# A change to a kernel

A Trainium2 kernel in raw Bass. Each change is traced through the code before it is run; then its result is given, and at the end why.

## The inputs

From the reference program:

~~~python
kernel_name = 'mk_macaron_d2_jaxref_r8_5182d2'
~~~

The reference program's inputs, by name, type and shape:

~~~text
L0_attn_hidden_states: float32 [2, 1024, 256]
L0_attn_Wq: float32 [256, 256]
L0_attn_Wk: float32 [256, 256]
L0_attn_Wv: float32 [256, 256]
L0_attn_Wo: float32 [256, 256]
L0_ffn_proj1: float32 [1024, 256]
L0_ffn_proj1_bias: float32 [1024]
L0_ffn_proj2: float32 [256, 1024]
L0_ffn_proj2_bias: float32 [256]
L0_ffn_gate_w: float32 [256, 8]
L1_attn_Wq: float32 [2048, 256]
L1_attn_Wk: float32 [512, 256]
L1_attn_Wv: float32 [512, 256]
L1_attn_Wo: float32 [256, 2048]
L1_attn_bo: float32 [256]
L1_ffn_W1: float32 [6, 1024, 256]
L1_ffn_B1: float32 [6, 1024]
L1_ffn_W2: float32 [6, 256, 1024]
L1_ffn_B2: float32 [6, 256]
L1_ffn_LN_G: float32 [5, 256]
L1_ffn_LN_B: float32 [5, 256]
~~~

## The kernel

This version passes the check below. Parts that the changes do not touch are left out, as marked.

~~~python
from contextlib import ExitStack
import concourse.bass as bass
import numpy as np
from concourse import mybir
from concourse.alu_op_type import AluOpType as ALU
PART = 128
BATCH, SEQ, DIM = 2, 1024, 256
TOKENS = BATCH * SEQ
HIDDEN = 1024
BLOCKS = 6
CHUNK = 512
CHUNKS = TOKENS // CHUNK
TILES = TOKENS // PART
TPC = CHUNK // PART
KD = DIM // PART
# ... lines 16 to 21 left out
GROUP = 4
GROUPS = BATCH * HEADS // GROUP
QT = SEQ // PART
# ... lines 25 to 42 left out
SECOND_ROT = 6 * KD * HIDDEN - (V_ROWS + QT * DIM + 2 * CHUNK)
# ... lines 44 to 47 left out
def build(nc, a):
# ... lines 49 to 52 left out
    with ctx:
        def sb(name, shape, dt=f32, stack=ctx):
            return stack.enter_context(nc.sbuf_tensor(name, shape, dt))
        def sem(name):
            return ctx.enter_context(nc.semaphore(name))
# ... lines 58 to 62 left out
        xTf = sb("xTf", [PART, KD, CHUNK])
# ... lines 64 to 75 left out
        negmax = sb("negmax", [PART, 2, QT])
        rowsum = sb("rowsum", [PART, 2, QT])
        rowinv = sb("rowinv", [PART, 2, QT])
# ... lines 79 to 92 left out
        v_sb = sb("v_sb", [PART, 2, QT, HD1], f32r, att)
# ... lines 94 to 103 left out
        nmT = sb("nmT", [GROUP * QT, 2, 2, PART], f32r, att)
# ... lines 105 to 109 left out
        ctx_n = sb("ctx_n", [PART, QT, DIM], f32, att)
# ... lines 111 to 125 left out
        ps = ctx.enter_context(nc.psum_tensor("ps", [PART, 8, CHUNK], f32))
        HPS, YPS, TPS = 0, 4, 6
        y_ps = ps[:, YPS:YPS + 2, :].rearrange("p b (t e) -> p (b t) e", e=DIM)
# ... lines 129 to 180 left out
        exp_done = sem("exp_done")
# ... lines 182 to 189 left out
        misc_high = sem("misc_high")
        misc_free = sem("misc_free")
# ... lines 192 to 214 left out
        def walk(p, engine, step):
            def at(blk, c, par, kind):
                return p.g0 + CHUNKS * blk + c, p.s0 + CHUNKS * blk + c, c, blk, par, kind
            def block_steps(blk, par, kind, before):
# ... lines 219 to 221 left out
                elif p.k == 2:
# ... lines 223 to 246 left out
        def wait(e, semaphore, v):
            if positive(v):
                e.wait_ge(semaphore, v)
        def wait_apart(e, *waits):
# ... lines 251 to 254 left out
            for semaphore, v in waits:
                wait(e, semaphore, v)
        def pe_transpose_chunk(pe, s):
            pe.wait_ge(xn_ready, s + 1)
            wait(pe, aff_done, s)
            for k in range(KD):
                for t in range(TPC):
                    last = nc.tensor.transpose(ps[:, TPS + k, t * PART:(t + 1) * PART],
                                               xn[:, t, k * PART:(k + 1) * PART], ident[:])
            last.then_inc(tr_ready, 1)
        def pe_step(pe, p, at, prev):
# ... lines 266 to 272 left out
            def mm1(j):
                wait(pe, gelu_done, HT * g + j + 1 - 4)
                first = True
                for wp, xp in PARTS:
                    for k in range(KD):
                        last = nc.tensor.matmul(
                            ps[:, HPS + j % 4, :],
                            w[par][:, wp, 0, k * HIDDEN + j * PART:k * HIDDEN + (j + 1) * PART],
                            xT[:, xp, k, bass.ds(c * CHUNK, CHUNK)], start=first,
                            stop=(wp, xp) == (0, 0) and k == KD - 1)
                        first = False
                last.then_inc(hid_ready, 1)
            for j in range(HT):
# ... lines 286 to 290 left out
                elif prev is not None:
# ... lines 292 to 298 left out
        def pe_second(pe, at, j):
            g, s, c, blk, par, kind = at
            pe.wait_ge(low_done, HT * g + j + 1)
            for t in range(TPC):
                if j == 0 and t % 2 == 0:
                    wait(pe, y_free, 2 * g - 1 + t // 2)
                for n, (hp, wp) in enumerate(PARTS):
                    last = nc.tensor.matmul(
                        y_ps[:, t, :], hid[:, hp, j % 4, t * PART:(t + 1) * PART],
                        w[par][:, wp, 1, j * DIM:(j + 1) * DIM],
                        start=j == 0 and n == 0 and t % 2 == 0, stop=j == HT - 1 and n == 2,
                        skip_group_check=True)
# ... lines 311 to 320 left out
        def act_affine(act, s, c, row):
            wait_apart(act, (tr_ready, s + 1),
                       (xT_ready, s))
            for k in range(KD):
                last = nc.scalar.activation(xTf[:, k, :], ps[:, TPS + k, :], ACT.Identity,
# ... lines 326 to 329 left out
            nc.scalar.activation(xT[:, 0, :, bass.ds(c * CHUNK, CHUNK)], xTf[:], ACT.Copy)\
                .then_inc(xTh_done, 1)
        def act_step(act, p, at, prev):
            g, s, c, blk, par, kind = at
            def gelu(j):
                wait_apart(act, (hid_ready, HT * g + j + 1),
                           (low_done, HT * g + j + 1 - 4))
                nc.scalar.activation(gel[:, j % 4, :], ps[:, HPS + j % 4, :], ACT.Gelu,
                                     bias=b1[:, bass.ds((p.tab + blk) * HT + j, 1)]).then_inc(gelu_done, 1)
            def high(j):
                act.wait_ge(gelu_done, HT * g + j + 1)
                wait(act, mm2_done, HT * g + j + 1 - 4)
                nc.scalar.activation(hid[:, 0, j % 4, :], gel[:, j % 4, :], ACT.Copy).then_inc(round_done, 1)
# ... lines 343 to 375 left out
        def dve_norm(dve, s, c, inner, xb_made, before, chunks=1, early=False):
# ... lines 377 to 386 left out
            def src(t):
                return rb[:, t, :] if inner else x[:, bass.ds(c * TPC + t, 1), :]
            def statistics():
                for t in range(tiles):
                    last = nc.vector.bn_stats(stats[:, t, :], src(t))
# ... lines 392 to 407 left out
            def apply(chunk):
                assert n[0] == NORM_LINKS
                if not early:
                    wait(dve, tr_ready, s + chunk)
                elif chunk:
                    dve.wait_ge(misc_ready, uses(GROUPS - 1, "n", chunk, 2 * chunk - 1) + 1)
                if not isinstance(xb_made, int) or xb_made > 0:
                    wait(dve, xb_ready, xb_made + chunk)
                for t in range(TPC):
                    at = chunk * TPC + t
                    last = nc.vector.tensor_scalar(xn[:, t, :], src(at), mv[:, at, 0:1], rstd[:, at:at + 1],
                                                   ALU.subtract, ALU.mult)
                last.then_inc(xn_early if early else xn_ready, 1)
            return [statistics, variance, newton, newton, newton] + [lambda k=k: apply(k) for k in range(chunks)]
        def dve_low_input(dve, s, c):
            dve.wait_ge(xTh_done, s + 1)
            chunk = bass.ds(c * CHUNK, CHUNK)
            nc.vector.tensor_tensor(xT[:, 1, :, chunk], xTf[:], xT[:, 0, :, chunk].bitcast(f32),
                                    ALU.subtract).then_inc(xT_ready, 1)
        def dve_step(dve, p, at, prev):
            g, s, c, blk, par, kind = at
            def low(j):
                dve.wait_ge(round_done, HT * g + j + 1)
                nc.vector.tensor_tensor(hid[:, 1, j % 4, :], gel[:, j % 4, :],
                                        hid[:, 0, j % 4, :].bitcast(f32), ALU.subtract).then_inc(low_done, 1)
# ... lines 433 to 510 left out
        def entry_high(act, p, quarters=range(4)):
            act.wait_ge(w_loaded, 16 * (p.n0 + 1))
            for q in quarters:
                nc.scalar.activation(quarter(w[p.n0 % 2][:, 0], q), quarter(entry_raw(p), q), ACT.Copy)\
                    .then_inc(w_high, 1)
        def entry_low(e, engine, p, quarters):
            for q in quarters:
                e.wait_ge(w_high, 4 * p.n0 + q + 1)
                engine.tensor_tensor(quarter(w[p.n0 % 2][:, 1], q), quarter(entry_raw(p), q),
                                     quarter(w[p.n0 % 2][:, 0], q).bitcast(f32), ALU.subtract).then_inc(w_split, 1)
# ... lines 521 to 524 left out
        def act_split(act, p, at):
# ... lines 526 to 528 left out
            nc.scalar.activation(w_flat[1 - par][0][:, cols], wraw_flat[:, cols], ACT.Copy).then_inc(w_high, 1)
        def dve_split(dve, p, at):
# ... lines 531 to 533 left out
            nc.vector.tensor_tensor(w_flat[1 - par][1][:, cols], wraw_flat[:, cols],
                                    w_flat[1 - par][0][:, cols].bitcast(f32), ALU.subtract).then_inc(w_split, 1)
        def pool_post(pool, p, at):
# ... lines 537 to 539 left out
            elif p.l1 and kind == "inner":
# ... lines 541 to 554 left out
        S_PS, AV_PS, MISC_PS = 0, 6, 7
# ... lines 556 to 588 left out
        def which_group(i1):
            return 1 if not isinstance(i1, int) or 0 < i1 < GROUPS - 1 else 2 * (i1 > 0)
# ... lines 591 to 593 left out
        def uses(i1, item, h, n):
            group = i1 + h // GROUP
            return A1_MISC * group + USES[which_group(group)][item, h % GROUP, n]
        def score_banks(qt):
            return (S_PS + qt, 1) if qt < 4 else (S_PS + 2 * (qt % 2), 2)
        def score_view(qt):
            bank, n = score_banks(qt)
            return ps[:, bank:bank + n, :].rearrange("p b n -> p (b n)")[:, 0:(qt + 1) * PART]
        def p_rows(qt):
            whole, at = (p_lo, P_AT(qt)) if qt < 4 else (p_hi, P_AT(qt) - P_AT(4))
            return whole[:, at:at + (qt + 1) * PART]
        BANK_USED = {0: -1, 1: -1, 2: 0, 3: 0, 4: 2, 5: 4, 6: 5, 7: 6}
        def key_tile(m):
            qc, kt = (0, m) if m < 4 else (1, m - 4)
            return qc, kt, max(0, kt - 4 * qc)
        def attention(e, engine, items):
            def run(i1, *span):
                group = [items(e, i1 + over) for over in (-1, 0, 1)]
                ahead = opening_items(e, engine) if isinstance(i1, int) and i1 == 0 else {}
                for item, head, n in in_order(engine, *span):
                    for part in ahead.pop((item, head, n), ()):
                        part()
                    group[head // GROUP + 1][item](head % GROUP, n)
                assert not ahead
            run(0, range(-1, GROUP), 0, 2 * GROUP)
            with e.Fori(1, GROUPS - 1) as i1:
                run(i1, range(GROUP), -1, 2 * GROUP)
            group = [items(e, GROUPS - 1 + over) for over in (-1, 0)]
            closing = closing_items(e, engine)
            for item, head, n in in_order(engine, range(GROUP + 1), -1, GROUP, 0):
                for at in [at for at in closing if at == (item, head, n)]:
                    closing.pop(at)()
                group[head // GROUP + 1][item](head % GROUP, n)
            assert not closing
        def opening_items(e, engine):
            p, at = phase(2), tail(phase(2))
            g, s, c = at[:3]
            if engine == "pe":
                def turned():
                    e.wait_ge(misc_free, uses(0, "w", 0, 1) + 1)
                    pe_transpose_chunk(e, s)
                return {("k", 0, 0): [lambda: pe_second(e, at, HT - 3), lambda: e.wait_ge(aff_done, s)],
                        ("k", 0, 1): [lambda: pe_second(e, at, HT - 2)],
                        ("v", 0, 0): [lambda: pe_second(e, at, HT - 1)],
                        ("t", 0, 0): [lambda: e.wait_ge(y_free, 2 * g + 2)],
                        ("s", 0, 6): [turned],
                        ("m", 0, 0): [lambda: e.wait_ge(aff_done, s + 1)]}
            if engine == "act":
                return {("exp", 0, 6): [lambda: act_affine(e, s, c, 0)]}
            norm = dve_norm(e, s, c, False, xb_before(p, at), s - p.s0 + p.norms0)
            return {("v", 0, 0): [lambda: dve_take(e, p, at)], ("v", 0, 1): norm[:1], ("q", 0, 1): norm[1:2],
                    ("max", 0, 0): norm[2:3], ("max", 0, 1): norm[3:4], ("max", 0, 2): norm[4:5],
                    ("max", 0, 3): norm[5:], ("max", 0, 7): [lambda: dve_low_input(e, s, c)]}
        def closing_items(e, engine):
            p = phase(3)
            if engine == "act":
                return {("high", 3, 10): lambda: entry_high(e, p, (0, 1))}
            if engine == "dve":
                norm = dve_early_norm(e, p)
                def begin():
                    e.wait_ge(misc_free, A1_MISC * (GROUPS - 2))
                    norm[0]()
# ... lines 656 to 661 stand in the diff
            at = {"k": 0, "v": 1, "q": 2 + h, "o": 6 + h}[which] * DIM
            if which == "o":
                return w_o1[:, part, h * DIM:(h + 1) * DIM]
            return w_kvq[:, part, at + k * HD1:at + (k + 1) * HD1]
        A1_PIECE = {"k": 0, "v": 1, "q": 2, "o": 6}
        def pe_att(pe, i1):
            i, b, g = group_of(i1)
            def scores(h, qt):
                u, width = GROUP * i + h, (qt + 1) * PART
                wait(pe, exp_done, QT * u + BANK_USED[qt])
                if qt == 0:
                    pe.wait_ge(misc_free, uses(i1, "q", h, 1) + 1)
                base = score_banks(qt)[0]
                for bank in range((width + CHUNK - 1) // CHUNK):
                    n = min(CHUNK, width - bank * CHUNK)
                    dst = ps[:, base + bank, 0:n]
                    q, k = slice(qt * PART, (qt + 1) * PART), slice(bank * CHUNK, bank * CHUNK + n)
                    diagonal = bank == qt // 4
                    for x3, (qp, kp) in enumerate(PARTS):
                        last = nc.tensor.matmul(dst, q_sb[:, h % 2, qp, q], k_sb[:, kp, k],
                                                start=x3 == 0, stop=x3 == 2 and not diagonal)
                    if diagonal:
                        last = nc.tensor.matmul(ps[:, base + bank, n - PART:n], ident_b[:], mask_b[:],
                                                start=False, stop=True)
                last.then_inc(s_ready, 1)
            def transpose(h, m):
                u, (qc, kt, q0) = GROUP * i + h, key_tile(m)
                if kt == 0:
                    pe.wait_ge(exp_done, QT * u + 4 * qc + 4)
                wait(pe, pt_low, 12 * u + m - 1)
                for qi in range(q0, TPC):
                    last = nc.tensor.transpose(ps[:, T_BANKS[m % 2], qi * PART:(qi + 1) * PART],
                                               p_rows(4 * qc + qi)[:, kt * PART:(kt + 1) * PART], ident[:])
                last.then_inc(pt_ready, 1)
            def product(h, m):
                u, (qc, kt, q0) = GROUP * i + h, key_tile(m)
                if h == 0 and m in (0, 8):
                    pe.wait_ge(misc_free, uses(i1, "w", 0, m // 8) + 1)
                pe.wait_ge(pt_low, 12 * u + m + 1)
                if kt == 0:
                    wait(pe, ctx_low, 2 * u + qc)
                cols = slice(q0 * PART, CHUNK)
                for n, (vp, pp) in enumerate(PARTS):
                    last = nc.tensor.matmul(ps[:, AV_PS, cols], v_sb[:, vp, kt, :], pT[:, pp, m % PT_SLOTS, cols],
                                            start=kt == 0 and n == 0, stop=kt == 3 + 4 * qc and n == 2)
                last.then_inc(av_done, 1)
# ... lines 708 to 718 stand in the diff
                last.then_inc(misc_ready, 1)
            def transpose_early(h, n):
                c, k = n // KD, n % KD
                pe.wait_ge(xn_early, c + 1)
                wait(pe, misc_free, uses(i1, "n", h, n))
                for t in range(TPC):
                    last = nc.tensor.transpose(ps[:, MISC_PS, t * PART:(t + 1) * PART],
                                               xn[:, t, k * PART:(k + 1) * PART], ident[:])
                last.then_inc(misc_ready, 1)
            def transpose_values(h, r):
                wait(pe, misc_free, uses(i1, "w", h, r))
                for t in range(TPC):
                    last = nc.tensor.transpose(ps[:, MISC_PS, t * PART:(t + 1) * PART],
                                               xTf[:, r, t * PART:(t + 1) * PART], ident[:])
                last.then_inc(misc_ready, 1)
            def out_tiles(t0, weight, done):
                for t in range(2):
                    for n, (cp, wp) in enumerate(PARTS):
                        last = nc.tensor.matmul(ps[:, MISC_PS, t * DIM:(t + 1) * DIM],
                                                ctxT[:, cp, (t0 + t) * PART:(t0 + t + 1) * PART], weight(wp),
                                                start=t == 0 and n == 0, stop=n == 2, skip_group_check=True)
                last.then_inc(done, 1)
            def head_output(h, r):
                pe.wait_ge(ctx_low, 2 * (GROUP * i + h) + r // 2 + 1)
                pe.wait_ge(misc_free, uses(i1, "wo", h, r))
                pe.wait_ge(w1_split, 10 * i1 + 6 + h + 1)
                out_tiles(2 * r, lambda wp: a1_piece(wp, "o", h), misc_ready)
            return dict(s=scores, t=transpose, m=product, wo=head_output, w=transpose_values, n=transpose_early,
                        q=lambda h, half: project("q", h, half), k=lambda h, half: project("k", h, half),
                        v=lambda h, half: project("v", h, half))
        def act_att(act, i1):
            i, b, g = group_of(i1)
            def exp(h, qt):
                u = GROUP * i + h
                act.wait_ge(max_ready, QT * u + qt + 1)
                wait(act, pt_ready, 12 * (u - 1) + (12 if qt >= 4 else 4))
                nc.scalar.activation(p_rows(qt), score_view(qt), ACT.Exp,
                                     bias=negmax[:, h % 2, qt:qt + 1],
                                     accum_out=rowsum[:, h % 2, qt:qt + 1]).then_inc(exp_done, 1)
            def high(h, m):
                u, q0 = GROUP * i + h, key_tile(m)[2]
                act.wait_ge(pt_ready, 12 * u + m + 1)
                wait(act, av_done, 12 * u + m + 1 - PT_SLOTS)
                nc.scalar.activation(pT[:, 0, m % PT_SLOTS, q0 * PART:],
                                     ps[:, T_BANKS[m % 2], q0 * PART:],
                                     ACT.Copy).then_inc(pt_high, 1)
            def ctx_part(h, qc):
                u, cols = GROUP * i + h, slice(qc * CHUNK, (qc + 1) * CHUNK)
                act.wait_ge(av_done, 12 * u + 4 + 8 * qc)
                wait(act, misc_ready, uses(i1, "wo", h - 1, 2 * qc + 1) + 1)
                nc.scalar.activation(ctxT[:, 0, cols], ps[:, AV_PS, :], ACT.Copy).then_inc(ctx_high, 1)
            def projected(which, h, half):
                act.wait_ge(misc_ready, uses(i1, which, h, half) + 1)
                if which == "w":
                    wait(act, av_done, 12 * GROUP * i - 4 * (1 - half))
                    dst = v_sb[:, 0, 4 * half:4 * half + 4, :].rearrange("p t n -> p (t n)")
# ... lines 775 to 781 stand in the diff
                nc.scalar.activation(xT[:, 0, k, c * CHUNK:(c + 1) * CHUNK], ps[:, MISC_PS, :], ACT.Copy)\
                    .then_inc(misc_high, 1)
            return dict(exp=exp, high=high, c=ctx_part, n=early,
                        q=lambda h, half: projected("q", h, half), k=lambda h, half: projected("k", h, half),
                        w=lambda h, half: projected("w", h, half))
        def dve_att(dve, i1):
            i, b, g = group_of(i1)
            def maximum(h, qt):
                dve.wait_ge(s_ready, QT * (GROUP * i + h) + qt + 1)
                nc.vector.tensor_reduce(negmax[:, h % 2, qt:qt + 1], score_view(qt), AX.X, ALU.max,
                                        negate=True).then_inc(max_ready, 1)
            def inverse(h, qt):
                dve.wait_ge(exp_done, QT * (GROUP * i + h) + qt + 1)
                nc.vector.reciprocal(rowinv[:, h % 2, qt:qt + 1], rowsum[:, h % 2, qt:qt + 1])\
                    .then_inc(inv_ready, 1)
            def low(h, m):
                q0 = key_tile(m)[2]
                dve.wait_ge(pt_high, 12 * (GROUP * i + h) + m + 1)
                nc.vector.tensor_tensor(pT[:, 1, m % PT_SLOTS, q0 * PART:],
                                        ps[:, T_BANKS[m % 2], q0 * PART:],
                                        pT[:, 0, m % PT_SLOTS, q0 * PART:].bitcast(f32),
                                        ALU.subtract).then_inc(pt_low, 1)
            def ctx_part(h, qc):
                u, cols = GROUP * i + h, slice(qc * CHUNK, (qc + 1) * CHUNK)
                dve.wait_ge(ctx_high, 2 * u + qc + 1)
                nc.vector.tensor_tensor(ctxT[:, 1, cols], ps[:, AV_PS, :],
                                        ctxT[:, 0, cols].bitcast(f32), ALU.subtract).then_inc(ctx_low, 1)
            def projected(which, h, half):
                dve.wait_ge(misc_high, A1_HIGHS * i1 + HIGHS[which_group(i1)][which, h, half] + 1)
# ... lines 811 to 821 stand in the diff
                if h == 0 and r == 0:
                    dve.wait_ge(bo_added, CHUNKS)
                for t in range(2):
                    dst = x[:, bass.ds(b * QT + 2 * r + t, 1), :].rearrange("p o e -> p (o e)")
                    last = nc.vector.scalar_tensor_tensor(dst, ps[:, MISC_PS, t * DIM:(t + 1) * DIM],
                                                          rowinv[:, h % 2, 2 * r + t:2 * r + t + 1], dst,
                                                          ALU.mult, ALU.add)
                last.then_inc(misc_free, 1)
            def early(h, n):
                c, k = n // KD, n % KD
                cols = slice(c * CHUNK, (c + 1) * CHUNK)
                dve.wait_ge(misc_high, A1_HIGHS * i1 + HIGHS[which_group(i1)]["n", h, n] + 1)
                nc.vector.tensor_tensor(xT[:, 1, k, cols], ps[:, MISC_PS, :], xT[:, 0, k, cols].bitcast(f32),
                                        ALU.subtract).then_inc(misc_free, 1)
            return dict(max=maximum, inv=inverse, low=low, c=ctx_part, v=take_values, wo=add_head, n=early,
                        q=lambda h, half: projected("q", h, half),
                        k=lambda h, half: projected("k", h, half), w=lambda h, half: projected("w", h, half))
        def last_use(piece):
            return max(n + 1 for uses_ in USES for (which, h, _), n in uses_.items()
                       if which not in "wn" and piece == A1_PIECE["o" if which == "wo" else which] + h)
        a1_raw = wraw_flat.rearrange("p (n e) -> p n e", e=DIM)
        def pool_split_a1(pool, i, first, pieces=range(10)):
            wait_apart(pool, (w1_loaded, 16 * (i + 1)))
            for piece in pieces:
                tile, at = (w_kvq, piece) if piece < 6 else (w_o1, piece - 6)
                cols = slice(at * DIM, (at + 1) * DIM)
                if not first:
                    wait_apart(pool, (misc_ready, A1_MISC * (i - 1) + last_use(piece)))
                nc.gpsimd.tensor_copy(tile[:, 0, cols], a1_raw[:, piece, :]).then_inc(w1_high, 1)
                pool.wait_ge(w1_high, 10 * i + piece + 1)
                nc.gpsimd.tensor_tensor(tile[:, 1, cols], a1_raw[:, piece, :], tile[:, 0, cols].bitcast(f32),
                                        ALU.subtract).then_inc(w1_split, 1)
        PIECES = [(qk, half) for qk in range(2) for half in range(KD)]
        N_PIECES = BATCH * CHUNKS // 2 * len(PIECES)
        def a0_split(piece):
            if piece == 3:
                return w_o, slice(0, KD * DIM), slice(V_W + KD * DIM, A0_W)
            cols = (slice(V_W, V_W + KD * DIM), slice(0, 2 * KD * DIM), slice(2 * KD * DIM, V_W))[piece]
            return w_qkv, cols, cols
        def rope_pieces(e, body):
            for n in range(N_PIECES):
                chunk, (qk, half) = n // len(PIECES), PIECES[n % len(PIECES)]
                body(n, chunk * CHUNK, chunk * CHUNK % SEQ, qk, half, n % 2)
        def pe_project_a0(pe):
            pe.wait_ge(xT_ready, S_ATT[0])
            def piece(n, token, seq, qk, half, slot):
                if n >= 2:
                    pe.wait_ge(rope_taken, n - 1)
                for swap in range(2):
                    pe.wait_ge(a_low, qk + 2)
                    first = True
                    for wp, xp in PARTS:
                        for k in range(KD):
                            at = ((2 * qk + swap) * KD + k) * DIM + half * PART
                            last = nc.tensor.matmul(ps[:, 2 * slot + swap, :], w_qkv[:, wp, at:at + PART],
                                                    xT[:, xp, k, bass.ds(token, CHUNK)], start=first,
                                                    stop=(wp, xp) == (0, 0) and k == KD - 1)
# ... lines 879 to 881 left out
            def values(t):
                wait(pe, v_taken, t - 3)
                first = True
                for wp, xp in PARTS:
                    for k in range(KD):
                        last = nc.tensor.matmul(ps[:, 4 + t % 4, 0:DIM],
                                                xT[:, xp, k, t * PART:(t + 1) * PART],
                                                w_qkv[:, wp, V_W + k * DIM:V_W + (k + 1) * DIM], start=first,
                                                stop=(wp, xp) == (0, 0) and k == KD - 1)
# ... lines 891 to 895 left out
        def act_split_a0(act):
            act.wait_ge(a_loaded, 16)
            act.wait_ge(mm2_done, HT * CHUNKS)
            for piece in range(4):
                tile, to, of = a0_split(piece)
                nc.scalar.activation(tile[:, 0, to], xb_flat[:, of], ACT.Copy).then_inc(a_high, 1)
        def dve_split_a0(dve):
            for piece in range(4):
                tile, to, of = a0_split(piece)
                dve.wait_ge(a_high, piece + 1)
                nc.vector.tensor_tensor(tile[:, 1, to], xb_flat[:, of], tile[:, 0, to].bitcast(f32), ALU.subtract)\
                    .then_inc(a_low, 1)
        def act_project_a0(act):
            def piece(n, token, seq, qk, half, slot):
                act.wait_ge(v_ready, n + 1)
                nc.scalar.activation(v_f[:, n, 0:HEADS * VW].rearrange("p (h d) -> p h d", h=HEADS)[:, :, 0:HD0],
                                     ps[:, 4 + n % 4, 0:DIM].rearrange("p (h d) -> p h d", h=HEADS),
                                     ACT.Copy).then_inc(v_taken, 1)
# ... lines 914 to 916 left out
                nc.scalar.activation(rope_hl[:, 0, slot, :], rope[:, 2, slot, :], ACT.Copy)\
# ... lines 918 to 920 left out
        def dve_project_a0(dve):
            def low_part(n):
                dve.wait_ge(rope_high, n + 1)
                nc.vector.tensor_tensor(rope_hl[:, 1, n % 2, :], rope[:, 2, n % 2, :],
                                        rope_hl[:, 0, n % 2, :].bitcast(f32), ALU.subtract).then_inc(rope_low, 1)
            def piece(n, token, seq, qk, half, slot):
                dve.wait_ge(proj_ready, n + 1)
                for term in range(2):
                    nc.vector.tensor_tensor(rope[:, term, slot, :], ps[:, 2 * slot + term, :],
# ... lines 930 to 945 left out
                    pool.wait_ge(proj_ready, N_PIECES)
                    pool.wait_ge(v_ready, TILES)
                nc.gpsimd.memset(buffer[:, 1, :, :].bitcast(f32), 1.0).then_inc(k_ones, 1)
        def sp_project_a0(sp, load):
            def load_heads(g):
                if g >= 3:
                    sp.wait_ge(t_ready, T_GROUP * (g - 2))
                b, first = g // GROUP, g % GROUP * GROUP
                for a in range(2):
                    for qk, parts in enumerate(((0, 0, 1), (0, 1, 0))):
                        for r, part in enumerate(parts):
                            row = a * HROW + r * HD0
                            sp.dma_start(QK[g % 3][row:row + HD0, qk, :, :].bitcast(f32),
                                         qk_dram[qk, first * HD0:(first + GROUP) * HD0, part, b * SEQ:(b + 1) * SEQ]
                                         .rearrange("(p a d) n -> a d p n", p=2, a=2)[a]).then_inc(qk_loaded[g % 3], 16)
            def load_maxima(g):
                sp.wait_ge(ring_free, RING.index(("N", g)) + 1)
                for h in range(GROUP):
                    for part in range(2):
                        row = h % 2 * HROW + STACK + part
                        sp.dma_start(QK[g % 3][row:row + 1, 0, h // 2, :].rearrange("o (t n) -> o t n", n=PART)
                                     .bitcast(f32),
                                     nmT[h * QT:(h + 1) * QT, g % 2, part, :].bitcast(f32))\
                            .then_inc(mx_loaded[g % 3], 16)
            def piece(n, token, seq, qk, half, slot):
                sp.wait_ge(rope_low, n + 1)
                sp.dma_start(qk_dram[qk, half * PART:(half + 1) * PART, :, bass.ds(token, CHUNK)],
                             rope_hl[:, :, slot, :].bitcast(f32)).then_inc(rope_stored[slot], 16)
                if n == N_PIECES // 2:
                    for stored in rope_stored:
                        sp.wait_ge(stored, 16 * N_PIECES // 4)
                    sp.wait_ge(k_ones, 1)
                    load_heads(0)
            rope_pieces(sp, piece)
            sp.wait_ge(a_low, 4)
            load(1, 0, xb_raw)
            sp.wait_ge(k_ones, 3)
            for g in (1, 2):
                load_heads(g)
            for stored in rope_stored:
                sp.wait_ge(stored, 16 * N_PIECES // 2)
            for g in range(GROUPS):
# ... lines 988 to 995 stand in the diff
        AV0_PS = 6
        def plan_a0():
            todo, last_t = [], T_GROUP * GROUPS
            def rows_of(j):
                g, (u, p) = j // T_GROUP, divmod(j % T_GROUP, 2)
                todo.append(("U", g, u, p))
                if j % T_GROUP == T_GROUP - 1:
                    todo.append(("J", g))
                if g and j % T_GROUP == 1:
                    todo.append(("N", g - 1))
            for j in range(T_GROUP + AHEAD):
                rows_of(j)
            late, steps = {}, last_t // 2
            def rows_beside(i, half):
                j = T_GROUP + AHEAD + 2 * i + half
                if j < last_t:
                    rows_of(j)
                elif j == last_t + 1:
                    todo.append(("N", GROUPS - 1))
            for i in range(steps + AV_LAG):
                if i < steps:
                    todo += [("T", i // len(TILE_STEPS), i % len(TILE_STEPS), p) for p in range(2)]
                rows_beside(i, 0)
                if i >= AV_LAG:
                    g, s = divmod(i - AV_LAG, len(TILE_STEPS))
                    todo.append(("A", g, s))
                    qc, kt = TILE_STEPS[s]
                    if kt == 4 * qc + 3:
                        todo.append(("X", g, qc))
                        late.setdefault(i + 1, []).append(("C", g, qc))
                        if qc and g % GROUP == GROUP - 1:
                            b = g // GROUP
                            for n in range(4):
                                late.setdefault(i + 2 + n // 2, []).append(("E", b, n // 2, n % 2))
                                late.setdefault(i + 4 + n // 2, []).append(("O", b, n))
                rows_beside(i, 1)
                todo += late.pop(i, [])
            for i in sorted(late):
                todo += late[i]
            return todo
        PLAN = plan_a0()
        RING = [item for word in PLAN if word[0] in "UNCEO"
                for item in ([(*word, a) for a in range(2)] if word[0] == "U" else [word])]
        BY_BOTH = [item for item in RING if item[0] in "NE"]
        def run_a0(todo):
            for word in PLAN:
                if word[0] in todo:
                    todo[word[0]](*word[1:])
        def tile_step(s):
            qc, kt = TILE_STEPS[s]
            q0 = max(0, kt - 4 * qc) * PART
            return qc, kt, q0, CHUNK - q0, kt >= 4 * qc
        def row_step(u):
            qt, kc = ROW_STEPS[u]
            return qt, kc, min(CHUNK, (qt + 1) * PART - kc * CHUNK), kc == qt // 4
        def ring_bank(item):
            n = RING.index(item)
            return n, ps[:, RING_PS[n % 3], :]
        def pe_attend_a0(pe):
            def ring(item):
                n, bank = ring_bank(item)
                wait(pe, ring_free, n - 2)
                return bank
            def causal(a, dst, turned, part):
                rows64 = slice(a * HROW, (a + 1) * HROW)
                at = (2 * turned + part) * PART
                return nc.tensor.matmul(dst[:, part * HROW:(part + 1) * HROW], steps_b[rows64, at:at + PART],
                                        steps_b[rows64, 4 * PART:4 * PART + HROW], start=False, stop=part == 1)
            def rows(g, u, p):
                qt, kc, width, diagonal = row_step(u)
                if (u, p) == (0, 0):
                    pe.wait_ge(qk_loaded[g % 3], 192 * (g // 3 + 1))
                dst = [ring(("U", g, u, p, a)) for a in range(2)]
                last = [None, None]
                for a in range(2):
                    stack = slice(a * HROW, a * HROW + STACK)
                    last[a] = nc.tensor.matmul(dst[a][:, 0:width], QK[g % 3][stack, 0, p, qt * PART:(qt + 1) * PART],
                                               QK[g % 3][stack, 1, p, kc * CHUNK:kc * CHUNK + width],
                                               start=True, stop=not diagonal)
                for part in range(2 if diagonal else 0):
                    for a in range(2):
                        last[a] = causal(a, dst[a][:, width - PART:width], 0, part)
                for a in range(2):
                    last[a].then_inc(ring_ready, 1)
            def tiles(g, s, p):
                qc, kt, q0, width, diagonal = tile_step(s)
                i = T_GROUP * g + 2 * s + p
                if (s, p) == (0, 0):
                    pe.wait_ge(mx_loaded[g % 3], 128 * (g // 3 + 1))
                wait(pe, t_exp, i - 1)
                dst = [ps[:, 2 * p + a, 0:width] for a in range(2)]
                for a in range(2):
                    stack = slice(a * HROW, a * HROW + STACK + 2)
                    last = nc.tensor.matmul(dst[a], QK[g % 3][stack, 1, p, kt * PART:(kt + 1) * PART],
                                            QK[g % 3][stack, 0, p, qc * CHUNK + q0:(qc + 1) * CHUNK],
                                            start=True, stop=not diagonal)
                for part in range(2 if diagonal else 0):
                    for a in range(2):
                        last = causal(a, dst[a], 1, part)
                last.then_inc(t_ready, 1)
            def weighted(g, s):
                qc, kt, q0, width, _ = tile_step(s)
                step = len(TILE_STEPS) * g + s
                pe.wait_ge(t_exp, 2 * step + 2)
                if kt == 0:
                    wait(pe, ctx_taken, 2 * g + qc)
                for h in range(GROUP):
                    mine = slice(32 * h, 32 * h + 32)
                    at = (g % GROUP * GROUP + h) * VW
# ... lines 1105 to 1111 stand in the diff
                pe.wait_ge(max_joined, g + 1)
                nc.tensor.transpose(dst[:, 0:PART], nmx[:, g % 2, :], ident[:]).then_inc(ring_ready, 1)
            def turn_context(g, qc):
                dst = ring(("C", g, qc))
                pe.wait_ge(ctx_taken, 2 * g + qc + 1)
                for t in range(TPC):
                    last = nc.tensor.transpose(dst[:, t * PART:(t + 1) * PART],
                                               ctx_raw[:, qc, t * PART:(t + 1) * PART], ident[:])
                last.then_inc(ring_ready, 1)
            def turn_back(b, k, half):
                dst = ring(("E", b, k, half))
                pe.wait_ge(ring_free, RING.index(("C", GROUP * b + GROUP - 1, 1)) + 1)
                for t in range(TPC):
                    last = nc.tensor.transpose(dst[:, t * PART:(t + 1) * PART],
                                               ctx_n[:, TPC * half + t, k * PART:(k + 1) * PART], ident[:])
                last.then_inc(ring_ready, 1)
            def output(b, r):
                dst = ring(("O", b, r))
                pe.wait_ge(ring_free, RING.index(("E", b, 1, 1)) + 1)
                pe.wait_ge(a_low, 4)
                first = True
                for t in range(2):
                    tok = slice((2 * r + t) * PART, (2 * r + t + 1) * PART)
                    for cp, wp in PARTS:
                        for k in range(KD):
                            last = nc.tensor.matmul(dst[:, t * DIM:(t + 1) * DIM], ctxT0[:, cp, k, tok],
                                                    w_o[:, wp, k * DIM:(k + 1) * DIM], start=first,
                                                    stop=(cp, wp) == (0, 0) and k == KD - 1, skip_group_check=True)
                            first = False
                last.then_inc(ring_ready, 1)
            run_a0(dict(U=rows, T=tiles, A=weighted, N=turn_maxima, C=turn_context, E=turn_back, O=output))
        def act_attend_a0(act):
            def tiles(g, s, p):
                width = tile_step(s)[3]
                step = len(TILE_STEPS) * g + s
                act.wait_ge(t_ready, 2 * step + p + 1)
                wait(act, av0_done, step - P_STEPS + 1)
                nc.scalar.activation(pT0[:, step % P_STEPS, 2 * p:2 * p + 2, 0:width],
                                     ps[:, 2 * p:2 * p + 2, 0:width], ACT.Exp).then_inc(t_exp, 1)
            def take_context(g, qc):
                act.wait_ge(av0_done, len(TILE_STEPS) * g + 8 * qc + 4)
                if g:
                    act.wait_ge(ring_ready, RING.index(("C", g - 1, qc)) + 1)
                nc.scalar.activation(ctx_raw[:, qc, :], ps[:, AV0_PS, :], ACT.Copy).then_inc(ctx_taken, 1)
            def high_maxima(g):
                n, src = ring_bank(("N", g))
# ... lines 1158 to 1160 left out
                nc.scalar.activation(nmT[:, g % 2, 0, :], src[0:GROUP * QT, 0:PART], ACT.Copy).then_inc(ring_high, 1)
            def high_context(b, k, half):
                n, src = ring_bank(("E", b, k, half))
# ... lines 1164 to 1166 left out
                nc.scalar.activation(ctxT0[:, 0, k, half * CHUNK:(half + 1) * CHUNK], src, ACT.Copy)\
                    .then_inc(ring_high, 1)
            run_a0(dict(T=tiles, X=take_context, N=high_maxima, E=high_context))
        def dve_attend_a0(dve):
            def rows(g, u, p):
                qt, kc, width, _ = row_step(u)
                for a in range(2):
                    n, src = ring_bank(("U", g, u, p, a))
                    at = (GROUP * kc + 2 * p + a) * QT + qt
                    dve.wait_ge(ring_ready, n + 1)
                    nc.vector.tensor_reduce(nmx[:, g % 2, at:at + 1], src[:, 0:width], AX.X, ALU.max, negate=True)\
                        .then_inc(ring_free, 1)
            def join_maxima(g):
                dve.wait_ge(ring_free, RING.index(("U", g, len(ROW_STEPS) - 1, 1, 1)) + 1)
                low, high = (nmx[:, g % 2, c * GROUP * QT:(c + 1) * GROUP * QT]
                             .rearrange("p (h t) -> p h t", t=QT)[:, :, 4:QT] for c in range(2))
                nc.vector.tensor_tensor(low, low, high, ALU.min).then_inc(max_joined, 1)
            def low_maxima(g):
                _, src = ring_bank(("N", g))
                dve.wait_ge(ring_high, BY_BOTH.index(("N", g)) + 1)
                nc.vector.tensor_tensor(nmT[:, g % 2, 1, :], src[0:GROUP * QT, 0:PART],
                                        nmT[:, g % 2, 0, :].bitcast(f32), ALU.subtract).then_inc(ring_free, 1)
            def normalise(g, qc):
                n, src = ring_bank(("C", g, qc))
                src = src.rearrange("p (t h d) -> p t h d", t=TPC, h=GROUP)
# ... lines 1192 to 1194 left out
                nc.vector.reciprocal(rec[:], src[:, :, :, HD0:HD0 + 1].rearrange("p t h o -> p t (h o)"))\
# ... lines 1196 to 1198 left out
                for t in range(TPC):
                    last = nc.vector.tensor_tensor(
                        ctx_n[:, TPC * qc + t, at:at + GROUP * HD0].rearrange("p (h d) -> p h d", h=GROUP),
                        src[:, t, :, 0:HD0], rec[:, t, :].unsqueeze(2).broadcast_to([PART, GROUP, HD0]), ALU.mult)
                last.then_inc(ring_free, 1)
            def low_context(b, k, half):
                _, src = ring_bank(("E", b, k, half))
                cols = slice(half * CHUNK, (half + 1) * CHUNK)
                dve.wait_ge(ring_high, BY_BOTH.index(("E", b, k, half)) + 1)
                nc.vector.tensor_tensor(ctxT0[:, 1, k, cols], src, ctxT0[:, 0, k, cols].bitcast(f32), ALU.subtract)\
                    .then_inc(ring_free, 1)
            def output(b, r):
                n, src = ring_bank(("O", b, r))
                dst = x[:, b * QT + 2 * r:b * QT + 2 * r + 2, :]
                dve.wait_ge(ring_ready, n + 1)
                nc.vector.tensor_tensor(dst, src.rearrange("p (t e) -> p t e", t=2), dst, ALU.add)\
# ... lines 1215 to 1218 left out
        ATT_END = {0: (ring_free, len(RING)), 1: (misc_free, A1_MISC * GROUPS + 2 * EARLY)}
# ... lines 1220 to 1397 left out
    row, col, half = np.arange(PART)[:, None] % HROW, np.arange(PART)[None], PART // 2
# ... lines 1399 to 1433 left out
~~~

## The check

Each version is built for the chip and then run in the instruction-level simulator with its race detector on. The run must end, and the outputs must be finite and agree with the reference within bounds. A version can fail by a data race, a semaphore race, a deadlock, NaN or inf, wrong values, a read of memory that it has not written, or a refusal by the build. The simulator fills memory that was never written with NaN and refuses most reads of bytes that still belong to an earlier tile.

## Change 1, to the kernel above

~~~diff
--- before.py
+++ after.py
@@ -656,6 +656,8 @@
                 return {("max", 0, 6): begin, ("max", 0, 7): norm[1], ("low", 0, 3): norm[2], ("low", 0, 6): norm[3],
                         ("low", 0, 8): norm[4], ("max", 1, 1): norm[5], ("max", 2, 1): norm[6]}
             return {}
+        def projection_bank(which, half):
+            return S_PS + (which == "v") if which in ("k", "v") and half else MISC_PS
         def group_of(i1):
             return i1, i1 // (GROUPS // BATCH), i1 % (GROUPS // BATCH)
         def a1_piece(part, which, h=0, k=0):
@@ -708,11 +710,16 @@
             def project(which, h, half):
                 pe.wait_ge(w1_split, 10 * i1 + A1_PIECE[which] + h + 1)
                 pe.wait_ge(xT_ready, S_ATT[1] - (2 if isinstance(i1, int) and i1 == 0 else 0))
-                wait(pe, misc_free, uses(i1, which, h, half))
+                if projection_bank(which, half) != MISC_PS:
+                    wait(pe, exp_done, QT * GROUP * i - 1)
+                elif (which, h, half) in (("v", 0, 0), ("q", 0, 0)):
+                    pe.wait_ge(misc_free, uses(i1, which, h, half) - 1)
+                else:
+                    wait(pe, misc_free, uses(i1, which, h, half))
                 first = True
                 for wp, xp in PARTS:
                     for k in range(KD):
-                        last = nc.tensor.matmul(ps[:, MISC_PS, :], a1_piece(wp, which, h, k),
+                        last = nc.tensor.matmul(ps[:, projection_bank(which, half), :], a1_piece(wp, which, h, k),
                                                 xT[:, xp, k, bass.ds(b * SEQ + half * CHUNK, CHUNK)],
                                                 start=first, stop=(wp, xp) == (0, 0) and k == KD - 1)
                         first = False
@@ -775,7 +782,8 @@
                 else:
                     wait(act, s_ready, QT * (GROUP * i + h - (which == "q")))
                     dst = (k_sb if which == "k" else q_sb[:, h % 2])[:, 0, half * CHUNK:(half + 1) * CHUNK]
-                nc.scalar.activation(dst, ps[:, MISC_PS, :], ACT.Copy).then_inc(misc_high, 1)
+                src = ps[:, projection_bank(which, half), :]
+                nc.scalar.activation(dst, src, ACT.Copy).then_inc(misc_high, 1)
             def early(h, n):
                 c, k = n // KD, n % KD
                 act.wait_ge(misc_ready, uses(i1, "n", h, n) + 1)
@@ -811,11 +819,11 @@
                 cols = slice(half * CHUNK, (half + 1) * CHUNK)
                 whole, rest = (v_sb[:, part, 4 * half:4 * half + 4, :].rearrange("p t n -> p (t n)") if which == "w"
                                else (k_sb if which == "k" else q_sb[:, h % 2])[:, part, cols] for part in (0, 1))
-                nc.vector.tensor_tensor(rest, ps[:, MISC_PS, :], whole.bitcast(f32), ALU.subtract)\
-                    .then_inc(misc_free, 1)
+                src = ps[:, projection_bank(which, half), :]
+                nc.vector.tensor_tensor(rest, src, whole.bitcast(f32), ALU.subtract).then_inc(misc_free, 1)
             def take_values(h, half):
                 dve.wait_ge(misc_ready, uses(i1, "v", h, half) + 1)
-                nc.vector.tensor_copy(xTf[:, half, :], ps[:, MISC_PS, :]).then_inc(misc_free, 1)
+                nc.vector.tensor_copy(xTf[:, half, :], ps[:, projection_bank("v", half), :]).then_inc(misc_free, 1)
             def add_head(h, r):
                 dve.wait_ge(misc_ready, uses(i1, "wo", h, r) + 1)
                 dve.wait_ge(inv_ready, QT * (GROUP * i + h) + 2 * r + 2)
@@ -988,8 +996,8 @@
                 load_maxima(g)
                 if 1 <= g < GROUPS - 2:
                     load_heads(g + 2)
-        TILE_STEPS = [(qc, kt) for qc in range(2) for kt in range(4 * qc + 4)]
-        ROW_STEPS = [(3, 0), (2, 0), (1, 0), (0, 0), (7, 1), (6, 1), (5, 1), (4, 1), (4, 0), (5, 0), (6, 0), (7, 0)]
+        TILE_STEPS = [(0, kt) for kt in range(4)] + [(1, kt) for kt in (0, 5, 1, 6, 2, 7, 3, 4)]
+        ROW_STEPS = [(4, 0), (0, 0), (5, 0), (6, 0), (3, 0), (2, 0), (1, 0), (4, 1), (7, 0), (6, 1), (7, 1), (5, 1)]
         T_GROUP = 2 * len(TILE_STEPS)
         AHEAD, AV_LAG = 8, 1
         RING_PS = (4, 5, 7)
@@ -1105,7 +1113,7 @@
                     last = nc.tensor.matmul(ps[mine, AV0_PS, q0:q0 + width],
                                             v_f[:, g // GROUP * QT + kt, at:at + 32],
                                             pT0[:, step % P_STEPS, h, 0:width], start=kt == 0,
-                                            stop=kt == 4 * qc + 3, skip_group_check=True)
+                                            stop=(qc, kt) in ((0, 3), TILE_STEPS[-1]), skip_group_check=True)
                 last.then_inc(av0_done, 1)
             def turn_maxima(g):
                 dst = ring(("N", g))
~~~

### Trace

1. The diff, hunk by hunk.
- New `projection_bank(which, half)`: k and v with half 1 go to PSUM banks 0 and 1, everything else to `MISC_PS` = 7.
- `project` (PE): output bank, and the waits on `exp_done` and `misc_free`.
- `projected` on ACT: source bank for k/q/w.
- `projected` and `take_values` on DVE: source bank.
- `TILE_STEPS`: the qc = 1 key tiles go in the order 0,5,1,6,2,7,3,4. `ROW_STEPS`: a new order. Touched: `PLAN`, `RING`, `pT0`, bank 6, `nmx`, `t_exp`, `av0_done`, `ctx_taken`.
- `weighted` (PE): the `stop` flag.

2. Projection banks. Bank 0 was last held by score tile qt = 6 (`S_PS + 2 * (qt % 2), 2` gives banks 0 and 1), and qt = 7 holds banks 2 and 3. Is the new wait `exp_done, QT * GROUP * i - 1` enough? For i = 1 it is 31. The last head before is u = 3, whose qt = 6 exp is number 8*3 + 7 = 31. It closes. That exp itself waits for `max_ready`, so the DVE maximum is past too.

3. For i = 0 the value is -1, and `wait` skips it. Banks 0 and 1 then held hidden tiles of the preceding MLP: `HPS + j % 4`, so j = 4 and j = 5. PE runs `pe_second(e, at, HT - 3)`, j = 5, before `("k", 0, 0)`, and that waits `low_done` for j = 5. The low part follows `round_done`, which follows the gelu of j = 5, and so that of j = 4 in ACT's strict FIFO. Bank reads of j = 4 and 5 are over before k half 1 and v half 1 write.

4. Scores into bank 0 after the projection: `scores` at qt = 0 waits `misc_free, uses(i1, "q", h, 1) + 1`. If k and v precede q in the use numbering, their DVE reads are counted there. The numbering (`USES`) and the order are in lines left out. The `- 1` in the waits of ("v",0,0) and ("q",0,0) fits k half 1 and v half 1 being the use just before each, which no longer sits in bank 7; this also rests on the left-out order. No fault is shown by the printed lines.

5. `ROW_STEPS`. Is every pair present? (0..3, 0), (4..7, 0) and (4..7, 1): twelve pairs, each once. Widths follow from `row_step`: (4,0) gives min(512, 640) = 512 and not diagonal; (4,1) gives 128, diagonal; (5,1) 256, diagonal. Columns `at = (GROUP * kc + 2 * p + a) * QT + qt` do not depend on order. `join_maxima` waits for the `ring_free` of `len(ROW_STEPS) - 1`, the last U in the plan, whichever pair that is. It closes.

6. `TILE_STEPS`, indices: s = 0..3 are (0,0)..(0,3); s = 4 (1,0), 5 (1,5), 6 (1,1), 7 (1,6), 8 (1,2), 9 (1,7), 10 (1,3), 11 (1,4). `T_GROUP` stays 24. `weighted` still opens with kt = 0 at s = 4, full width 512 (q0 = 0), so `start` covers every column before the narrower tiles. `stop` falls at s = 3 and s = 11. Accumulation is complete only after s = 11.

7. Who else depends on the last tile being kt = 7? `plan_a0` does, unchanged: `if kt == 4 * qc + 3: todo.append(("X", g, qc))`. For qc = 0 it is s = 3, i = 4, as before. For qc = 1 the condition holds at s = 9, that is at i = 10 (AV_LAG = 1), two steps before the end. Does `take_context` then read early? It waits `av0_done, len(TILE_STEPS) * g + 8 * qc + 4`: for g = 0, qc = 1 that is 12. It does not read early; it must wait for weighted steps 10 and 11.

8. Can these finish while ACT stands there? The plan words around it, g = 0:
 - i = 10: T(0,10,0), T(0,10,1), A(0,9), X(0,1).
 - i = 11: T(0,11,0), T(0,11,1), A(0,10), then late C(0,1).
 - i = 12: T(1,0,·), A(0,11).
 `run_a0` walks the same `PLAN` on each engine. ACT's sequence is exps of step 10, X(0,1), exps of step 11. Before X, ACT has issued 22 `t_exp` increments (steps 0..10, two each).
 PE: A(0,9) brings `av0_done` to 10. A(0,10) waits `t_exp` 2*10 + 2 = 22, satisfied, and brings 11. A(0,11) waits `t_exp` 24, and the 23rd and 24th increments come from ACT's step 11 exps, behind X. X wants `av0_done` 12, which only A(0,11) gives. This is a cycle.

9. Is there any way out? ACT runs its stream in order, and `act.wait_ge(av0_done, ...)` is unconditional. The only printed increments are one per `weighted` and one per `tiles` on ACT. PE is blocked a second time: C(0,1) comes at the end of i = 11, from `late.setdefault(i + 1, [])` with i = 10, and `turn_context` waits `ctx_taken, 2 * g + qc + 1` = 2. That increment is X(0,1) itself. So PE stops before it even reaches A(0,11), with `av0_done` at 11.

10. In the earlier order, kt = 7 was s = 11, X came at i = 12 after A(0,11), and the exps of step 11 were ahead of it; the cycle is new with this order.

11. Does anything fail before this? The A0 attention is the first to run (`act_split_a0` waits `mm2_done` of one block's chunks), so the projection changes of the second attention are met later. Before i = 10 of group 0, the exps write `pT0` slots guarded by `av0_done, step - P_STEPS + 1`, and the score banks 2p, 2p+1 by `t_exp, i - 1`; both count steps, so the order of kt does not matter. The ring items ahead of it are unchanged in number. No earlier fault appears.

12. Weighing. The projection rebanking holds in the printed lines, subject to the left-out use numbering. The context hand-over is certain on every schedule: ACT waits for `av0_done` 12 while PE waits for `ctx_taken` 2 and, behind that, `t_exp` 24. The forecast is a deadlock in the first attention, in group 0 at its second query chunk.

Verdict before the run: it deadlocks (chance of passing: 2 in 100).

### Result

The version deadlocked.

~~~text
DeadlockException: Deadlock detected!
simulate(): machine quiescent with 18 timeline(s) still parked — deadlock:
  Core 0: ACT waits for PE, PE waits for ACT.
  The program has branches, so an instruction said to be still to come may never run.
  Core 0: ACT is stuck at I-1367 (Activation, kernel.py:1163): av0_done (Sem148) is 11 and must be >= 12. PE I-12526 (Matmult, kernel.py:1113) would add 1, but comes 27 
~~~

## Trying a fix

Steps 7 to 9 found it: ACT's `av0_done` 11 against 12 is X(0,1) in `take_context`, before A(0,11) can run. The message is cut after "comes 27". `plan_a0` must place X after the last listed tile; lowering the wait would read bank 6 unfinished.

~~~diff
--- before.py
+++ after.py
@@ -1029,5 +1029,5 @@
                     todo.append(("A", g, s))
                     qc, kt = TILE_STEPS[s]
-                    if kt == 4 * qc + 3:
+                    if (qc, kt) in ((0, 3), TILE_STEPS[-1]):
                         todo.append(("X", g, qc))
                         late.setdefault(i + 1, []).append(("C", g, qc))
~~~

X(g,1) and its late C, E and O items return to s = 11, after A(g,11), so the exps of step 11 precede the hand-over and `av0_done` can reach 12 per group. Ring items return to their earlier places. The `stop` flag already names the same steps. The remaining risk is the second attention, which the deadlock hid: its banks 0 and 1 and the `- 1` waits rest on left-out use numbering, likely sound. Chance of passing: 88 in 100.

The patched version passed the check.

The run confirms that X after A(g,11) ends the deadlock and that the outputs agree; the patched version was not run on a chip. It cures the fault, keeps each hunk of the change and adds no wait. The pass fits the forecast's guess that the left-out use numbering suits banks 0 and 1 and the `- 1` waits, but no run tested those hunks alone. The printed code shows no other place to mend.

## Why change 1 failed

The rule comes from the code: in a plan that each engine walks in order, what a word waits for may not depend, directly or through other engines, on work that stands later in that word's own queue. Before the change, the tile with `kt == 4 * qc + 3` was also the last of its query chunk, and that protected these lines. By the code a chip would hang on the same waits; not run.

The trace in hindsight. The forecast was right, and by the real cause. Steps 7 to 9 decided it; step 8 showed the cycle through A(0,11) and step 9 moved PE's stop to the earlier C(0,1). Step 4 rested on the left-out `USES` numbering and order; the failing run stopped in the first attention and did not reach it. The patched version keeps those lines, so its pass settles that doubt for the simulator only.

To carry over. When a step table is reordered, find every test that marks the last step by its value, such as `kt == 4 * qc + 3`, and recount where the planned consumer then falls in each engine's order against the semaphore value it waits for.
